# A change to a kernel

A Trainium2 kernel in raw Bass. Each change is traced through the code before it is run; then its result is given, and at the end why.

## The inputs

From the reference program:

~~~python
kernel_name = 'mk_decoder_postln_d4_seqx_r4_c4b520'
~~~

The reference program's inputs, by name, type and shape:

~~~text
x: float32 [8, 256, 256]
ctx_1024: float32 [8, 77, 256]
L0_attn_qkv_w: float32 [256, 768]
L0_attn_qkv_b: float32 [768]
L0_attn_w1_write: float32 [256, 64]
L0_attn_w2_write: float32 [256, 64]
L0_attn_w1_read: float32 [256, 64]
L0_attn_w2_read: float32 [256, 64]
L0_attn_kv_geo_w: float32 [256, 512]
L0_attn_out_w: float32 [256, 256]
L0_attn_out_b: float32 [256]
L0_attn_kv_gate: float32 []
L0_attn_mem_scale: float32 [16]
L0_attn_decay_logits: float32 [16]
L0_xattn_ln1_w: float32 [256]
L0_xattn_ln1_b: float32 [256]
L0_xattn_ln2_w: float32 [256]
L0_xattn_ln2_b: float32 [256]
L0_xattn_Wq: float32 [256, 1024]
L0_xattn_Wkv: float32 [256, 2048]
L0_xattn_Wo: float32 [1024, 256]
L0_ffn_router_w: float32 [256, 8]
L0_ffn_w1: float32 [8, 256, 256]
L0_ffn_w2: float32 [8, 256, 256]
L0_ffn_shared_gate_up: float32 [256, 512]
L0_ffn_shared_down: float32 [256, 256]
L0_ffn_shared_gate_w: float32 [256, 1]
L1_attn_Wq: float32 [256, 256]
L1_attn_bq: float32 [256]
L1_attn_Wk: float32 [256, 256]
L1_attn_bk: float32 [256]
L1_attn_Wv: float32 [256, 256]
L1_attn_bv: float32 [256]
L1_xattn_ln1_g: float32 [256]
L1_xattn_ln1_b: float32 [256]
L1_xattn_ln2_g: float32 [256]
L1_xattn_ln2_b: float32 [256]
L1_xattn_Wq: float32 [256, 1024]
L1_xattn_Wkv: float32 [256, 2048]
L1_xattn_Wo: float32 [1024, 256]
L1_ffn_expert_sel: float32 [16, 256]
L1_ffn_keys: float32 [16, 256, 64]
L1_ffn_values: float32 [16, 64, 256]
L1_ffn_route_scale: float32 [1]
L2_attn_Wq_w: float32 [256, 256]
L2_attn_Wq_b: float32 [256]
L2_attn_Wk_w: float32 [256, 256]
L2_attn_Wk_b: float32 [256]
L2_attn_Wv_w: float32 [256, 256]
L2_attn_Wv_b: float32 [256]
L2_attn_Wo_w: float32 [256, 256]
L2_attn_Wo_b: float32 [256]
L2_xattn_Wq: float32 [256, 256]
L2_xattn_bq: float32 [256]
L2_xattn_Wk: float32 [256, 256]
L2_xattn_bk: float32 [256]
L2_xattn_Wv: float32 [256, 256]
L2_xattn_bv: float32 [256]
L2_xattn_Wp: float32 [256, 256]
L2_xattn_bp: float32 [256]
L2_ffn_rhs: float32 [256, 256]
L3_attn_W_in: float32 [1024, 256]
L3_attn_b_in: float32 [1024]
L3_attn_W_gate: float32 [512, 256]
L3_attn_b_gate: float32 [512]
L3_attn_W_out: float32 [256, 512]
L3_attn_b_out: float32 [256]
L3_attn_A_log: float32 [512, 16]
L3_attn_B_mat: float32 [512, 16]
L3_attn_C_mat: float32 [512, 16]
L3_attn_D_vec: float32 [512]
L3_xattn_Wq: float32 [256, 256]
L3_xattn_bq: float32 [256]
L3_xattn_Wk: float32 [256, 256]
L3_xattn_bk: float32 [256]
L3_xattn_Wv: float32 [256, 256]
L3_xattn_bv: float32 [256]
L3_xattn_Wo: float32 [256, 256]
L3_xattn_bo: float32 [256]
L3_ffn_gate_w: float32 [256, 8]
L3_ffn_w1: float32 [8, 256, 1024]
L3_ffn_w2: float32 [8, 1024, 256]
~~~

## The kernel

This version passes the check below. Parts that the changes do not touch are left out, as marked.

~~~python
from collections import namedtuple
from contextlib import ExitStack
import numpy as np
import concourse.bass as bass
from concourse import mybir
F32 = mybir.dt.float32
BF16 = mybir.dt.bfloat16
I32 = mybir.dt.int32
U32 = mybir.dt.uint32
ALU = mybir.AluOpType
ACT = mybir.ActivationFunctionType
AX = mybir.AxisListType
P = 128
B = 8
T = 256
D = 256
C = D // P
TT = T // P
N = B * T
H = 16
# ... lines 21 to 23 left out
CTX = 77
EPS = 1e-5
MASKED = -1e30
BANK = 512
# ... lines 28 to 31 left out
XD = 64
XI = H * XD
# ... lines 34 to 47 left out
    at, out = 0, {}
# ... lines 49 to 78 left out
    at, n = table[name]
    v = image[:, at:at + n]
    return v.rearrange("p (c n) -> p c n", c=chunks) if chunks else v
def tail_dve(nc, S, dve, meanwhile=None):
# ... lines 83 to 86 left out
        last = nc.vector.bn_aggr(S.mv[:, tt, :], S.bst[:, tt, :])
# ... lines 88 to 95 left out
        last = nc.vector.tensor_scalar(S.yn[:, tt, :], S.ysb[:, tt, :], S.mv[:, tt, 0:1], S.rstd[:, tt:tt + 1],
                                       ALU.subtract, ALU.mult)
# ... lines 98 to 119 left out
def tail_act(nc, S, act, slot, b):
# ... lines 121 to 123 left out
    nc.scalar.activation(S.x_t[:, :, bass.ds(b * T, T)],
                         S.O[:, slot, :].rearrange("p (c t) -> p c t", c=C), ACT.Copy).then_inc(S.o_free[slot], 1)
def pool_residual(nc, S, pool, b, bias=None):
# ... lines 127 to 135 left out
def dve_output(nc, S, dve, slot, meanwhile=None):
# ... lines 137 to 161 left out
def settle(engine, mark, total):
    engine.wait_ge(mark, total)
    engine.sem_inc(mark, -total)
def context_keys(nc, S, k, t):
    wk = part(S.arena[k % 2], PACK[k], "wk", C)
    for at, n in ((0, BANK), (BANK, B * CTX - BANK)):
# ... lines 168 to 171 left out
def cross16(nc, S, k, scale, first):
    W, TB, M = S.arena[k % 2], PACK[k], S.marks
    used = sum(n for _, n in TB.values())
    NK = B * CTX
    with ExitStack() as ctx:
        def sb(name, shape, dt=F32):
            return ctx.enter_context(nc.sbuf_tensor(f"{name}_{k}", shape, dt))
        v2 = W[:, used:used + B * H * 32].rearrange("p (b h m) -> p b h m", b=B, h=H)
# ... lines 180 to 186 left out
        attn_t = sb("attn_t", [P, 2, C, T])
# ... lines 188 to 217 left out
        def _(pe):
# ... lines 219 to 228 left out
            def values(pair):
                if pair >= 2:
                    pe.wait_ge(M.v_sb, pair - 1)
# ... lines 232 to 236 left out
                last.then_inc(M.v_full, 1)
# ... lines 238 to 276 left out
            def product(b, t):
                pe.wait_ge(M.exp_done, 2 * b + t + 1)
                if t == 0:
                    if b == 0:
                        pe.wait_ge(M.v_sb, B // 2)
# ... lines 282 to 365 left out
        def _(act):
            bk_even, bk_odd = part(W, TB, "bk_even"), part(W, TB, "bk_odd")
            even, odd = part(S.const, CONST, "even"), part(S.const, CONST, "odd")
            def queries(b):
                act.wait_ge(M.q_full, b + 1)
                for t in range(C):
                    last = nc.scalar.activation(q_pad[:, b % 3, 2 * t, :], S_q[:, t * T:(t + 1) * T], ACT.Identity,
                                                bias=bq_s[:, t:t + 1], scale=scale)
                last.then_inc(M.q_sb, 1)
            def exps(b, t):
                act.wait_ge(M.st_full, 2 * b + t + 1)
                nc.scalar.activation(prob_t[0:CTX, t, :, :, :].rearrange("p j s q -> p (j s q)"),
                                     S.R[0:CTX, :, :].rearrange("p a n -> p (a n)"), ACT.Exp).then_inc(M.exp_done, 1)
            def maxima(b):
                act.wait_ge(M.neg_full, b + 1)
                nc.scalar.activation(neg_t[:], S_q[0:H, 0:T], ACT.Copy).then_inc(M.neg_sb, 1)
# ... lines 382 to 387 left out
            for t in range(C):
                act.wait_ge(M.k_full, t + 1)
                nc.scalar.activation(k_nat[:, t, :], S.R[:, t, 0:NK], ACT.Identity, bias=bk_odd[:, t:t + 1], scale=odd).then_inc(M.k_sb, 1)
# ... lines 391 to 413 left out
        def _(dve):
# ... lines 415 to 446 left out
            nc.vector.tensor_scalar(bq_s[:], part(W, TB, "bq"), scale, None, ALU.mult).then_inc(M.setup, 1)
# ... lines 448 to 452 left out
            def values(pair):
                dve.wait_ge(M.v_full, pair + 1)
                for s in range(2):
                    heads = S.O[0:CTX, pair % 2, :].rearrange("p (b g m) -> p b g m", b=2, m=32)[:, :, :, 16 * s:16 * s + 16]
                    bias = bv[0:CTX, :].rearrange("p (g m) -> p g m", m=32)[:, :, 16 * s:16 * s + 16]
                    for i in range(2):
                        last = nc.vector.tensor_tensor(v2[0:CTX, 2 * pair + i, s:H:2, 16 * s:16 * s + 16], heads[:, i, :, :], bias, ALU.add)
                last.then_inc(M.v_sb, 1)
# ... lines 461 to 506 left out
def causal16(nc, S, k, scale):
    W, TB, M = S.arena[k % 2], PACK[k], S.marks
    used = sum(n for _, n in TB.values())
    with ExitStack() as ctx:
# ... lines 511 to 515 left out
        v2 = sb("v2", [P, 2, TT, H, 32])
# ... lines 517 to 520 left out
        attn_t = sb("attn_t", [P, 2, C, T])
# ... lines 522 to 558 left out
        def _(pe):
# ... lines 560 to 577 left out
            def values(b):
# ... lines 579 to 584 left out
                last.then_inc(M.v_full, 1)
# ... lines 586 to 609 left out
            def maxima_transposed(b):
# ... lines 611 to 613 left out
                else:
                    pe.wait_ge(M.v_sb, b + 1)
# ... lines 616 to 638 left out
            def product(b, t, kt):
                if kt == 0:
                    pe.wait_ge(M.exp_done, 3 * b + t + 1)
                    if t == 0:
                        pe.wait_ge(M.v_sb, b + 1)
# ... lines 644 to 658 left out
            def output(b):
# ... lines 660 to 663 left out
                if b + 3 < B:
                    pe.wait_ge(M.v_sb, b + 4)
# ... lines 666 to 670 left out
            def transposed(b):
                pe.wait_ge(M.yn_ready, b + 1)
                if b + 4 < B:
                    pe.wait_ge(M.v_sb, b + 5)
# ... lines 675 to 751 left out
        def _(act):
            bk_even, bk_odd = part(W, TB, "bk_even"), part(W, TB, "bk_odd")
            even, odd = part(S.const, CONST, "even"), part(S.const, CONST, "odd")
            def keys(b):
# ... lines 756 to 760 left out
                for t in range(C):
                    last = nc.scalar.activation(k_pad[:, b % 3, 2 * t, :], S_q[:, t * T:(t + 1) * T], ACT.Identity,
                                                bias=bk_even[:, t:t + 1], scale=even)
                last.then_inc(M.k_sb, 1)
            def queries(b):
                act.wait_ge(M.q_full, b + 1)
                for t in range(C):
                    last = nc.scalar.activation(q_pad[:, b % 3, 2 * t, :], S_q[:, t * T:(t + 1) * T], ACT.Identity,
                                                bias=bq_s[:, t:t + 1], scale=scale)
# ... lines 770 to 773 left out
            def maxima(b):
                act.wait_ge(M.neg_full, b + 1)
                nc.scalar.activation(neg_t[:], S_y[0:H, 0:T], ACT.Copy).then_inc(M.neg_sb, 1)
# ... lines 777 to 807 left out
        def _(dve):
# ... lines 809 to 816 left out
            def values(b):
                dve.wait_ge(M.v_full, b + 1)
# ... lines 819 to 824 left out
                last.then_inc(M.v_sb, 1)
# ... lines 826 to 851 left out
            nc.vector.tensor_scalar(bq_s[:], part(W, TB, "bq"), scale, None, ALU.mult).then_inc(M.setup, 1)
# ... lines 853 to 899 left out
def block16(nc, S, k, scale):
    W, TB, M = S.arena[k % 2], PACK[k], S.marks
    used = sum(n for _, n in TB.values())
    with ExitStack() as ctx:
# ... lines 904 to 908 left out
        v2 = sb("v2", [P, 3, TT, H, 32])
# ... lines 910 to 913 left out
        attn_t = sb("attn_t", [P, 2, C, T])
# ... lines 915 to 942 left out
        def _(pe):
# ... lines 944 to 959 left out
            def values(b):
# ... lines 961 to 966 left out
                last.then_inc(M.v_full, 1)
# ... lines 968 to 998 left out
            def maxima_transposed(b):
# ... lines 1000 to 1004 left out
                else:
                    pe.wait_ge(M.v_sb, b + 1)
# ... lines 1007 to 1009 left out
            def product(b):
                pe.wait_ge(M.exp_done, b + 1)
                pe.wait_ge(M.v_sb, b + 1)
# ... lines 1013 to 1033 left out
            def output(b):
                pe.wait_ge(M.attn_ready, b + 1)
                if b + 3 < B:
                    pe.wait_ge(M.v_sb, b + 4)
# ... lines 1038 to 1098 left out
        def _(act):
            bk_even, bk_odd = part(W, TB, "bk_even"), part(W, TB, "bk_odd")
            even, odd = part(S.const, CONST, "even"), part(S.const, CONST, "odd")
            def keys(b):
# ... lines 1103 to 1107 left out
                for t in range(C):
                    last = nc.scalar.activation(k_pad[:, b % 3, 2 * t, :], S_q[:, t * T:(t + 1) * T], ACT.Identity,
                                                bias=bk_even[:, t:t + 1], scale=even)
                last.then_inc(M.k_sb, 1)
            def queries(b):
                act.wait_ge(M.q_full, b + 1)
                for t in range(C):
                    last = nc.scalar.activation(q_pad[:, b % 3, 2 * t, :], S_q[:, t * T:(t + 1) * T], ACT.Identity,
                                                bias=bq_s[:, t:t + 1], scale=scale)
# ... lines 1117 to 1121 left out
            def maxima(b):
                act.wait_ge(M.neg_full, b + 1)
                nc.scalar.activation(neg_t[:], S_y[0:H, 0:T], ACT.Copy).then_inc(M.neg_sb, 1)
# ... lines 1125 to 1149 left out
        def _(dve):
# ... lines 1151 to 1158 left out
            def values(b):
                dve.wait_ge(M.v_full, b + 1)
# ... lines 1161 to 1166 left out
                last.then_inc(M.v_sb, 1)
# ... lines 1168 to 1195 left out
            nc.vector.tensor_scalar(bq_s[:], part(W, TB, "bq"), scale, None, ALU.mult).then_inc(M.setup, 1)
# ... lines 1197 to 1230 left out
def geometry16(nc, S, k, scale):
    W, TB, M = S.arena[k % 2], PACK[k], S.marks
    spare = S.arena[(k + 1) % 2]
# ... lines 1234 to 1237 left out
        at = [(i, name) for i in range(-AHEAD, B + 4) for name, of in jobs.items() if 0 <= i + of < B]
# ... lines 1239 to 1242 left out
    with ExitStack() as ctx:
        def sb(name, shape, dt=F32):
            return ctx.enter_context(nc.sbuf_tensor(f"{name}_{k}", shape, dt))
        v2 = W[:, used:used + 4 * TT * H * 32].rearrange("p (b t h m) -> p b t h m", b=4, t=TT, h=H)
# ... lines 1247 to 1260 left out
        met = scratch(RT * T).rearrange("p (j t) -> p j t", j=RT)
# ... lines 1262 to 1272 left out
        attn_t = sb("attn_t", [P, 2, C, T])
# ... lines 1274 to 1312 left out
        def _(pe):
# ... lines 1314 to 1452 left out
            def product(b, t, kt):
                if kt == 0:
                    pe.wait_ge(M.exp_done, 3 * b + t + 1)
                    if t == 0:
                        pe.wait_ge(M.v_sb, b + 1)
# ... lines 1458 to 1553 left out
            settle(pe, M.v_sb, B)
# ... lines 1555 to 1565 left out
        def _(act):
# ... lines 1567 to 1574 left out
            def line_parts(i, w, tt):
                if (i, f"l{'wr'[w]}{tt}") in line_at:
                    line_full()
                    nc.scalar.activation(lines[:, tt, w, :], S_q[:, 0:384], ACT.Copy).then_inc(M.qb_done, 1)
            def geometric(i, tt):
                if tt == 0 and (i, "ng0") in mixed_at:
                    mixed_full()
                    nc.scalar.activation(geo[:, 0, :, :].rearrange("p a n -> p (a n)"), S_y, ACT.Copy).then_inc(M.yb_done, 1)
                if tt == 1 and (i, "ng1") in line_at:
                    line_full()
                    nc.scalar.activation(geo[:, 1, :, :].rearrange("p a n -> p (a n)"), S_q, ACT.Copy).then_inc(M.qb_done, 1)
            def memory(i):
                if (i, "mem") in mixed_at:
                    mixed_full()
                    nc.scalar.activation(gate.rearrange("p t h -> p (t h)"), S_y[:, 0:TT * H], ACT.Exp, scale=-1.0).then_inc(M.yb_done, 1)
            def keys(i):
                if (i, "kt") in mixed_at:
# ... lines 1592 to 1595 left out
                    for t in range(C):
                        nc.scalar.activation(k_nat[:, t, :], S_y[:, t * T:(t + 1) * T], ACT.Identity, bias=even, scale=odd)
                    for t in range(C):
                        last = nc.scalar.activation(k_pad[:, b % 3, 2 * t, :], S_y[:, t * T:(t + 1) * T], ACT.Identity, bias=odd, scale=even)
                    last.then_inc(M.yb_done, 1)
                    act.drain().then_inc(M.k_sb, 1)
            def queries(i):
                if (i, "q") in line_at:
                    line_full()
                    for t in range(C):
                        last = nc.scalar.activation(q_pad[:, (i + 1) % 3, 2 * t, :], S_q[:, t * T:(t + 1) * T], ACT.Identity,
                                                    bias=bq_s[:, t:t + 1], scale=scale)
# ... lines 1608 to 1612 left out
            def maxima(b):
                mixed_full()
                nc.scalar.activation(neg_t[:], S_y[0:H, 0:T], ACT.Copy).then_inc(M.yb_done, 1)
                act.drain().then_inc(M.neg_sb, 1)
            def transposed(b):
                mixed_full()
                y = S_y if b < B - 1 else S_q
                nc.scalar.activation(S.x_t[:, :, b * T:(b + 1) * T], y.rearrange("p (c t) -> p c t", c=C), ACT.Copy)\
                    .then_inc(M.yb_done, 1)
            act.wait_ge(S.weights_ready[k], 16)
            nc.scalar.activation(lam[:], part(W, TB, "decay"), ACT.Exp, scale=-1.0)
            nc.scalar.activation(lam_rows[:], part(W, TB, "decay_rows"), ACT.Exp, scale=-1.0).then_inc(M.lam_exp, 1)
# ... lines 1625 to 1650 left out
        def _(dve):
# ... lines 1652 to 1684 left out
            def gated(b):
# ... lines 1686 to 1697 left out
                for s in range(2):
                    for tt in range(TT):
                        last = nc.vector.tensor_tensor(
                            v2[:, b % 4, tt, s:H:2, 16 * s:16 * s + 16],
                            kv[:, tt, 1, :].rearrange("p (g m) -> p g m", m=32)[:, :, 16 * s:16 * s + 16],
                            geo[:, tt, 1, :].rearrange("p (g m) -> p g m", m=32)[:, :, 16 * s:16 * s + 16], ALU.add)
                last.then_inc(M.v_sb, 1)
# ... lines 1705 to 1712 left out
            def quotient(b):
# ... lines 1714 to 1716 left out
                nc.vector.tensor_tensor(attn_t[:, b % 2, :, :].rearrange("p c t -> p (c t)"), S_num, rec[:], ALU.mult)\
# ... lines 1718 to 1739 left out
            nc.vector.tensor_scalar(bq_s[:], part(W, TB, "bq"), scale, None, ALU.mult).then_inc(M.setup, 1)
            nc.vector.memset(ones2[:], 0.0)
            nc.vector.memset(v2, 0.0)
# ... lines 1743 to 1789 left out
        def _(pool):
# ... lines 1791 to 1810 left out
            for i in range(-AHEAD, B + 3):
# ... lines 1812 to 1816 left out
                    nc.gpsimd.tensor_tensor(rstd[:, b % 2, :], rstd[:, b % 2, :], part(S.const, CONST, "neg_half")[:, 0:TT], ALU.pow)\
                        .then_inc(M.rstd_ready, 1)
                if i + 2 < B:
                    features(i + 2)
                if 0 <= b and b + 2 < B:
# ... lines 1822 to 1843 stand in the diff
        if b < 0:
            return 0
        at = PERCEIVER_JOBS.index(name)
        return job_at[b, at // 3, at % 3] + 1
    with ExitStack() as ctx:
        def sb(name, shape, dt=F32):
            return ctx.enter_context(nc.sbuf_tensor(f"{name}_{k}", shape, dt))
        q_t = [spare[:, 0:HP * T].rearrange("p (h t) -> p h t", h=HP), sb("q_t", [P, HP, T])[:]]
        at = HP * T
        k_t = [spare[:, at:at + HP * XK].rearrange("p (h n) -> p h n", h=HP), sb("k_t", [P, HP, XK])[:]]
        at += HP * XK
        v = [spare[:, at:at + 3 * XI].rearrange("p (c n) -> p c n", c=3), sb("v", [P, 3, XI])[:]]
        at += 3 * XI
# ... lines 1857 to 1862 stand in the diff
        keys_in = sb("keys_in", [P, 2, C, XK])
        prob = sb("prob", [P, 2, 2, XK])
        prob_t = sb("prob_t", [P, 2, 2, 3, T])
        neg_max = sb("neg_max", [P, 2, 2])
        den = sb("den", [P, 2, 2])
        rec = sb("rec", [P, 2, 2])
        attn_t = sb("attn_t", [P, 2, HP, T])
        lst = sb("lst", [P, TT, 6])
# ... lines 1871 to 1882 stand in the diff
        def _(pe):
            wq, wkv, wo = part(W, TB, "wq", C), part(W, TB, "wkv", C), part(W, TB, "wo", XI // P)
            def job(name, b, bank):
                keys = keys_in[:, b % 2, :, :]
                i = int(name[1:]) if name[1:].isdigit() else 0
                if name == "lat":
                    pe.wait_ge(M.lat_ready, b + 1)
                    for tt in range(TT):
                        for c in range(C):
                            last = nc.tensor.transpose(bank[:, (c * TT + tt) * P:(c * TT + tt + 1) * P], lat[:, tt, c * P:(c + 1) * P], S.ident)
                elif name[0] == "q":
                    for h in range(2):
                        for c in range(C):
# ... lines 1896 to 1903 stand in the diff
                elif name[0] == "v":
                    kc, n, first = KC[i // 2]
# ... lines 1906 to 1911 stand in the diff
                    n = LC[i][1]
                    for c in range(C):
                        last = nc.tensor.transpose(bank[:, c * P:c * P + n], ctx_n[0:n, i, c * P:(c + 1) * P], S.ident[0:n, 0:n])
                elif name[0] == "o":
                    pe.wait_ge(M.attn_ready, HP * (b + 1))
                    for c in range(HP):
                        last = nc.tensor.matmul(bank[:, 0:D], attn_t[:, b % 2, c, i * P:(i + 1) * P], wo[:, c, :],
                                                start=(c == 0), stop=(c == HP - 1))
                else:
                    pe.wait_ge(M.yn_ready, b + 1)
                    for c in range(C):
# ... lines 1923 to 1929 stand in the diff
                    n = job_at[b, hp, slot]
                    if n >= 1:
                        pe.wait_ge(M.x_done, n)
                    job(name, of, S_x)
            def scores(g):
                b, u = g // U, g % U
                hp, qt = u // TT, u % TT
                if u == 0:
                    if b == 0:
                        pe.wait_ge(M.first_done, len(FIRST))
                    else:
                        pe.wait_ge(M.x_done, jobs_until(b - 1, "k7"))
# ... lines 1942 to 1954 left out
                        last = nc.tensor.transpose(S.T[0:n, i, kc * P:(kc + 1) * P], prob[:, g % 2, i, first:first + n], S.ident)
                last.then_inc(M.t_full, 1)
            def product(m):
                b, hp = m // HP, m % HP
                pe.wait_ge(M.pt_dve, 2 * m + 2)
# ... lines 1960 to 1969 stand in the diff
                                                prob_t[0:n, m % 2, i, kc, :], start=(kc == 0), stop=(kc == len(KC) - 1), skip_group_check=True)
# ... lines 1971 to 1979 stand in the diff
                job(name, 0, S.O[:, n % 2, :])
            for m in range(B * HP + 1):
                b, hp = m // HP, m % HP
                if m < B * HP:
# ... lines 1984 to 1988 left out
                if m < B * HP:
                    transposes(2 * m)
                beside(b, hp, 1)
                if m < B * HP:
                    transposes(2 * m + 1)
                beside(b, hp, 2)
            for hp in range(1, HP):
                for slot in range(3):
                    if list(jobs(B, hp))[slot] in (("o0", B - 1), ("tail", B - 1)):
# ... lines 1998 to 2000 left out
            settle(pe, M.first_done, len(FIRST))
            settle(pe, M.cnt_sb, 1)
            if contexts:
                settle(pe, M.cn_ready, 1)
            settle(pe, M.x_done, len(steady))
            settle(pe, M.lat_ready, B)
            settle(pe, M.pt_dve, B * U)
            settle(pe, M.pt_act, B * U)
            settle(pe, M.rec_ready, B * U)
# ... lines 2010 to 2015 stand in the diff
            done = [0]
            ctx_w, ctx_b, lat_w, lat_b = (part(W, TB, name) for name in ("ctx_w", "ctx_b", "lat_w", "lat_b"))
            def context(b):
                for c in range(C):
                    last = nc.scalar.activation(keys_in[:, b % 2, c, 0:CTX], S.ctx_hat[:, c, b * CTX:(b + 1) * CTX], ACT.Identity,
                                                bias=ctx_b[:, c:c + 1], scale=ctx_w[:, c:c + 1])
                return last
            def job(name, b, bank, mark):
                i = int(name[1:]) if name[1:].isdigit() else 0
                if name == "lat" and b >= 1:
                    context(b)
                done[0] += 1
                act.wait_ge(M.xa_full, done[0])
                if name == "lat":
                    for c in range(C):
                        last = nc.scalar.activation(keys_in[:, b % 2, c, CTX:XK], bank[:, c * T:(c + 1) * T], ACT.Identity,
                                                    bias=lat_b[:, c:c + 1], scale=lat_w[:, c:c + 1])
                elif name[0] == "q":
                    last = nc.scalar.activation(q_t[b % 2][:, 2 * i:2 * i + 2, :].rearrange("p h t -> p (h t)"), bank, ACT.Copy, scale=XD ** -0.5)
# ... lines 2035 to 2040 stand in the diff
                                                bank[:, 0:2 * P].rearrange("p (c t) -> p c t", c=C)[:, :, 0:n], ACT.Copy)
                else:
                    last = nc.scalar.activation(S.x_t[:, :, b * T:(b + 1) * T], bank.rearrange("p (c t) -> p c t", c=C), ACT.Copy)
                last.then_inc(mark, 1)
            def beside(b, hp, slot):
                if (b, hp, slot) in job_at:
                    name, of = list(jobs(b, hp))[slot]
                    if name[0] in ACT_JOBS:
                        job(name, of, S_x, M.x_done)
            def exps(g):
                act.wait_ge(M.max_done, g + 1)
                for i in range(2):
                    last = nc.scalar.activation(prob[:, g % 2, i, :], S.R[:, g % 2, i * BANK:i * BANK + XK], ACT.Exp,
                                                bias=neg_max[:, g % 2, i:i + 1], accum_out=den[:, g % 2, i:i + 1])
                last.then_inc(M.exp_done, 1)
            def evacuate(g):
                m, qt = g // TT, g % TT
                act.wait_ge(M.t_full, g + 1)
                nc.scalar.activation(prob_t[:, m % 2, 1, :, qt * P:(qt + 1) * P],
# ... lines 2060 to 2069 stand in the diff
                if m < B * HP:
                    exps(2 * m)
                    exps(2 * m + 1)
                beside(b, hp, 0)
                if m < B * HP:
                    evacuate(2 * m)
                beside(b, hp, 1)
                if m < B * HP:
                    evacuate(2 * m + 1)
                beside(b, hp, 2)
            for hp in range(1, HP):
                for slot in range(3):
                    beside(B, hp, slot)
            settle(act, M.xa_full, done[0])
            settle(act, M.max_done, B * U)
        @block.vector
        def _(dve):
            done = [0]
            def job(name, b, bank, mark):
# ... lines 2089 to 2095 stand in the diff
                    dve.drain()
                    nc.vector.bn_stats(S.bst[:, i, :], S.ysb[:, i, :])
                    if i == TT - 1:
                        dve.drain()
                        for tt in range(TT):
                            last = nc.vector.bn_aggr(S.mv[:, tt, :], S.bst[:, tt, :])
                        last.then_inc(M.ln_stat, 1)
            def beside(b, hp, slot):
                if (b, hp, slot) in job_at:
                    name, of = list(jobs(b, hp))[slot]
                    if name[0] not in ACT_JOBS:
                        job(name, of, S_x, M.x_done)
# ... lines 2108 to 2122 left out
            def attended(m):
                b, hp = m // HP, m % HP
                dve.wait_ge(M.o_full, m + 1)
                nc.vector.tensor_copy(attn_t[:, b % 2, hp, :], S_o[:, 0:T]).then_inc(M.attn_ready, 1)
                if m == HP * (B - 1) - 1:
# ... lines 2128 to 2135 left out
            def latents(b):
                dve.wait_ge(M.lat_rstd, b + 1)
                for tt in range(TT):
                    last = nc.vector.tensor_scalar(lat[:, tt, :], S.x_nat[:, b * TT + tt, :], lmv[:, tt, 0:1], lrs[:, tt:tt + 1],
# ... lines 2140 to 2151 left out
            if contexts:
                nc.vector.memset(cmv[:], 1.0)
                dve.wait_ge(M.c_in, 16 * len(LC))
                for t, n in LC:
                    nc.vector.bn_stats(cst[0:n, t, :], ctx_n[0:n, t, :])
                dve.drain()
                for t, n in LC:
                    last = nc.vector.bn_aggr(cmv[0:n, t, :], cst[0:n, t, :])
                last.then_inc(M.c_stat, 1)
            latent_statistics(1)
            if contexts:
                dve.wait_ge(M.c_rstd, 1)
                for t, n in LC:
                    last = nc.vector.tensor_scalar(ctx_n[0:n, t, :], ctx_n[0:n, t, :], cmv[0:n, t, 0:1], crs[0:n, t:t + 1],
# ... lines 2166 to 2172 stand in the diff
            for m in range(B * HP + 1):
                b, hp = m // HP, m % HP
                if m < B * HP:
                    maxima(2 * m)
                    maxima(2 * m + 1)
                if m >= 1:
                    attended(m - 1)
                if m < B * HP:
# ... lines 2181 to 2183 left out
                if m < B * HP:
                    evacuate(2 * m)
                beside(b, hp, 1)
                if m < B * HP:
# ... lines 2188 to 2199 left out
            if contexts:
                settle(dve, M.c_in, 16 * len(LC))
                settle(dve, M.c_rstd, 1)
            settle(dve, M.xd_full, done[0])
            settle(dve, M.s_full, B * U)
            settle(dve, M.o_full, B * HP)
# ... lines 2206 to 2208 left out
        def _(pool):
# ... lines 2210 to 2221 left out
            if contexts:
# ... lines 2223 to 2225 left out
                nc.gpsimd.tensor_tensor(crs[:], crs[:], neg_half[:, 0:len(LC)], ALU.pow).then_inc(M.c_rstd, 1)
            latent_rstd(1)
            for m in range(B * HP):
                b, hp = m // HP, m % HP
# ... lines 2230 to 2234 left out
            if contexts:
# ... lines 2236 to 2250 left out
        last = nc.tensor.transpose(S.O[:, 0, i * P:(i + 1) * P], logits_t[:, i * P:(i + 1) * P], S.ident)
    last.then_inc(S.q_full, 1)
def act_logits(nc, S, act, logits_t):
    act.wait_ge(S.logits_full, 1)
    act.sem_inc(S.logits_full, -1)
    nc.scalar.activation(logits_t[:], S.T[:, 0, :], ACT.Copy).then_inc(S.logits_sb, 1)
# ... lines 2257 to 2260 left out
def dve_top(nc, S, dve, gate, prob, top, index, index_f, pick, n, experts):
# ... lines 2262 to 2265 left out
    for tt in range(NT):
        nc.vector.max_index(index[:, tt, :], top[:, tt, :], prob[:, tt, :])
    dve.drain()
    nc.vector.tensor_copy(index_f[:], index[:])
# ... lines 2270 to 2286 left out
def moe_silu(nc, S, k):
    W, TB = S.arena[k % 2], PACK[k]
# ... lines 2289 to 2296 left out
    w1_at, w2_at = TB["w1"][0], TB["w2"][0]
    plane = W[:, 0:J * D].rearrange("p (j t d) -> p j t d", j=K2, t=NT)
    with ExitStack() as ctx:
# ... lines 2300 to 2305 left out
        index = sb("index", [P, NT, 8], U32)
# ... lines 2307 to 2350 left out
        def _(sp):
# ... lines 2352 to 2360 left out
            for mark, n in ((G.x_rows, 16), (G.picked, 1), (G.counted, 1), (G.placed, 4), (G.tabled, 1), (G.rows_known, 1),
                            (G.experts_known, 1), (G.xt_full, NS), (G.xt_sb, NS), (G.hid_full, NS), (G.hid_sb, NS), (G.ht_full, NS),
                            (G.ht_sb, NS), (G.out_full, NS), (G.ye_sb, NS)):
                sp.sem_inc(mark, -n)
            settle(sp, G.past_all, 4)
            for mark, n in ((G.sh_gate_full, B), (G.sh_up_full, B), (G.sh_gate_sb, B), (G.sh_up_sb, B), (G.sh_prod, B), (G.sh_out_full, B),
                            (G.sh_scaled, EARLY), (G.sh_added, B), (G.weighed, 4), (G.joined, 4), (G.stat, 4), (G.rstd_ready, 4),
                            (G.normed, 4), (G.xt_new, B), (G.xt_done, B)):
                sp.sem_inc(mark, -n)
# ... lines 2370 to 2372 left out
        def _(pe):
# ... lines 2374 to 2390 left out
            def sh_out(b):
# ... lines 2392 to 2394 left out
                elif b > EARLY:
# ... lines 2396 to 2433 left out
            def rows_in(t):
# ... lines 2435 to 2437 left out
                elif t == 1:
# ... lines 2439 to 2505 left out
        def _(act):
# ... lines 2507 to 2517 left out
            def sh_up(b):
                act.wait_ge(G.sh_up_full, b + 1)
                nc.scalar.activation(up[:], S.R[:, 1, 0:FC * T], ACT.Copy).then_inc(G.sh_up_sb, 1)
            def sh_out(b):
# ... lines 2522 to 2525 left out
                for tt in range(TT):
                    last = nc.scalar.activation(scaled[:, tt, :], S.T[:, 1, tt * D:(tt + 1) * D], ACT.Copy,
                                                scale=shared_gate[:, b * TT + tt:b * TT + tt + 1])
# ... lines 2529 to 2794 left out
def moe_relu(nc, S, k):
    W, TB, M = S.arena[k % 2], PACK[k], S.marks
# ... lines 2797 to 2799 left out
    with ExitStack() as ctx:
# ... lines 2801 to 2804 left out
        index = sb("index", [P, NT, 8], U32)
# ... lines 2806 to 2901 left out
        def _(act):
# ... lines 2903 to 2905 left out
            nc.scalar.activation(prob[:], prob[:], ACT.Exp, scale=-1.0).then_inc(S.p_ready, 1)
            for j, bank in enumerate(banks):
                act.wait_ge(M.k_full, j + 1)
                nc.scalar.activation(gate_t[:, j * BANK:(j + 1) * BANK], bank[0:64, :], ACT.Copy).then_inc(M.k_sb, 1)
            settle(act, M.k_full, len(banks))
            def spread(b, half):
# ... lines 2912 to 2914 left out
                nc.scalar.activation(gates[:, half, :, :], S.T[:], ACT.Copy).then_inc(M.kg_ready, 1)
# ... lines 2916 to 3020 left out
def int8_product(nc, S, k):
    W, TB, M = S.arena[k % 2], PACK[k], S.marks
    with ExitStack() as ctx:
# ... lines 3024 to 3096 left out
        def _(act):
            def rows(b):
# ... lines 3099 to 3101 left out
                nc.scalar.activation(rows_q[:, b % 2, :, :].rearrange("p c t -> p (c t)"), S.T[:, b % 2, :], ACT.Identity,
                                     bias=unround[:, 0:1]).then_inc(M.rows_ready, 1)
# ... lines 3104 to 3109 left out
            nc.scalar.activation(rhs_q[:].rearrange("p c n -> p (c n)"), S.O[:, 0, :], ACT.Copy).then_inc(M.k_sb, 1)
# ... lines 3111 to 3203 left out
def selective_scan(nc, S, k):
    W, TB, M = S.arena[k % 2], PACK[k], S.marks
    spare = S.arena[(k + 1) % 2]
    used = sum(n for _, n in TB.values())
    CT, NS, DEEP, HELD, PAIR = 4, 16, 6, 10, 2
    UNITS = B // PAIR * CT
    STEPS = UNITS * NS
    with ExitStack() as ctx:
# ... lines 3212 to 3231 left out
        def of(name, ct):
# ... lines 3233 to 3244 left out
        def _(pe):
# ... lines 3246 to 3259 left out
            def inputs(i):
                if i >= 1:
                    pe.wait_ge(M.x_done, i)
                project(i, "wx", S_x, M.qd_full)
            def skipped(i):
                if i >= 2:
                    pe.wait_ge(M.prod_done, i - 1)
                pe.wait_ge(M.x_done, i + 1)
# ... lines 3268 to 3351 left out
        def _(act):
            def deltas(i):
                act.wait_ge(M.qa_full, 2 * i + 1)
                nc.scalar.activation(delta[:, i % 2, :], S_d, ACT.Relu, bias=of("bd", i % CT)).then_inc(M.d_done, 1)
            def inputs(i):
                act.wait_ge(M.qd_full, i + 1)
                nc.scalar.activation(xp[:, i % 2, :], S_x, ACT.Identity, bias=of("bx", i % CT)).then_inc(M.x_done, 1)
            def gates(i):
                act.wait_ge(M.qa_full, 2 * i + 2)
                nc.scalar.activation(gated[:, i % 3, :], S_d, ACT.Tanh, bias=half_bg[:, i % CT, :], scale=0.5).then_inc(M.g_done, 1)
            def decays(i, n):
# ... lines 3363 to 3365 left out
                nc.scalar.activation(decay[:, q % DEEP, :].rearrange("p (b t) -> p b t", b=PAIR)[:, :, 1:T],
                                     delta[:, i % 2, :].rearrange("p (b t) -> p b t", b=PAIR)[:, :, 1:T], ACT.Exp,
                                     scale=neg_a[:, i % CT, n:n + 1]).then_inc(M.exp_done, 1)
# ... lines 3369 to 3372 left out
            def odd_part(i):
                act.wait_ge(M.odd_full, i + 1)
                nc.scalar.activation(odd[:], sums(i, 1), ACT.Copy).then_inc(M.odd_sb, 1)
# ... lines 3376 to 3418 left out
        def _(dve):
            def weighted(i):
                dve.wait_ge(M.d_done, i + 1)
                dve.wait_ge(M.x_done, i + 1)
# ... lines 3423 to 3500 left out
def moe_capacity(nc, S, k, out):
    W, TB, M = S.arena[k % 2], PACK[k], S.marks
    FC = F3 // P
# ... lines 3504 to 3506 left out
    spare = S.arena[(k + 1) % 2]
# ... lines 3508 to 3510 left out
    with ExitStack() as ctx:
# ... lines 3512 to 3543 left out
        w1 = sb("w1", [P, 2, C, F3])
        w2 = sb("w2", [P, 2, FC, D])
# ... lines 3546 to 3551 left out
        def _(sp):
            def weights(e, s):
                sp.dma_start(w1[:, s, :, :], S.w1_dram[e * P:(e + 1) * P, :].rearrange("p (c f) -> p c f", c=C)).then_inc(S.ew_ready[s], 16)
                sp.dma_start(w2[:, s, :, :], S.w2_dram[e * P:(e + 1) * P, :].rearrange("p (c f) -> p c f", c=FC)).then_inc(S.ew_ready[s], 16)
# ... lines 3556 to 3574 left out
        def _(pe):
# ... lines 3576 to 3588 left out
            nc.tensor.matmul(S.O[:, 1, 0:NT * E3], tri, flat, start=True, stop=True).then_inc(S.v_full, 1)
# ... lines 3590 to 3598 left out
            last.then_inc(S.v_full, 1)
# ... lines 3600 to 3606 left out
            last.then_inc(S.v_full, 1)
# ... lines 3608 to 3690 left out
        def _(act):
# ... lines 3692 to 3695 left out
            def transposes():
                for c in range(C):
                    act.wait_ge(S.at_full, 1)
                    act.sem_inc(S.at_full, -1)
                    nc.scalar.activation(xe_t[:, c, :], S.T[:, c, 0:CAP], ACT.Copy).then_inc(S.t_free[c], 1)
            transposes()
            for e in range(E3):
# ... lines 3703 to 3710 left out
                if e == 0:
                    settle(act, M.rstd_ready, 1)
                    for tt in range(HALF, NT):
                        last = nc.scalar.activation(y[:, tt, :], S.x_nat[:, tt, :], ACT.Identity, bias=shift[:, tt:tt + 1], scale=rstd[:, tt:tt + 1])
# ... lines 3715 to 3719 left out
                for h in range(2):
                    third = S.O[:, 1, 0:P] if e < E3 - 1 else S.T[:, 0, 0:P]
                    last = nc.scalar.activation(ye[0:HB, s, 2, h * P:(h + 1) * P], third[h * HB:(h + 1) * HB, :], ACT.Copy)
# ... lines 3723 to 3725 left out
        def _(dve):
# ... lines 3727 to 3754 left out
            dve.wait_ge(S.v_full, 1)
            dve.sem_inc(S.v_full, -1)
# ... lines 3757 to 3792 left out
            dve.wait_ge(S.v_full, 1)
            dve.sem_inc(S.v_full, -1)
# ... lines 3795 to 3801 left out
            dve.wait_ge(S.v_full, 1)
            dve.sem_inc(S.v_full, -1)
# ... lines 3804 to 3926 left out
def decoder(nc, dram, layers=range(12)):
    with ExitStack() as ctx:
        S = Shared()
# ... lines 3930 to 3935 left out
        S.max_ready = sem("max_ready")
        S.p_ready = sem("p_ready")
        S.o_full = sem("o_full")
        S.q_full = sem("q_full")
        S.logits_full = sem("logits_full")
        S.logits_sb = sem("logits_sb")
        S.v_full = sem("v_full")
        S.v_full_act = sem("v_full_act")
        S.h_full = sem("h_full")
        S.h_full_up = sem("h_full_up")
        S.y_full = sem("y_full")
        S.at_full = sem("at_full")
        S.yt_full = sem("yt_full")
        S.ln_stat = sem("ln_stat")
        S.ln_rstd = sem("ln_rstd")
        S.yn_ready_pe = sem("yn_ready_pe")
        S.yn_ready_pool = sem("yn_ready_pool")
        S.yn_free = sem("yn_free")
        S.x_ready = sem("x_ready")
        S.xres_ready = sem("xres_ready")
        S.xres_free = sem("xres_free")
        S.xc_ready = sem("xc_ready")
        S.xc_free = sem("xc_free")
        S.setup_act = sem("setup_act")
        S.setup_dve = sem("setup_dve")
        S.hid_free = sem("hid_free")
        S.h_ready = sem("h_ready")
        S.sg_ready = sem("sg_ready")
        S.sh_ready = sem("sh_ready")
        S.to_ready = sem("to_ready")
        S.scattered = sem("scattered")
        S.ye_free = sem("ye_free")
        S.ye_ready = sem("ye_ready")
        S.out_stored = sem("out_stored")
        S.r_free = sems("r_free")
        S.t_free = sems("t_free")
        S.o_free = sems("o_free")
        S.ew_ready = sems("ew_ready")
        S.ew_free = sems("ew_free")
        S.fetched = sems("fetched", 4)
        S.sent = sems("sent")
        S.rows_fetched = sems("rows_fetched", 8)
        S.rows_sent = sems("rows_sent", 6)
        S.xe_free = sems("xe_free")
        S.weights_ready = sems("weights_ready", len(PACK))
        S.marks = Marks(*[sem(f"a_{name}") for name in Marks._fields])
        loaded = ctx.enter_context(nc.semaphore("loaded"))
        set_up = ctx.enter_context(nc.semaphore("set_up"))
        S.x_nat = sb("x_nat", [P, B * TT, D])
        S.x_pad = sb("x_t", [P, C, N + 1])
        S.x_t = S.x_pad[:, :, 0:N]
        S.ctx_t = sb("ctx_t", [P, C, B * CTX])
        S.ctx_hat = sb("ctx_hat", [P, C, B * CTX])
        S.const = sb("const", [P, sum(n for _, n in CONST.values())])
        S.masks = sb("masks", [P, 3, P], BF16)
        ident_b = sb("ident_b", [P, P], BF16)
        S.arena = [sb(f"arena{i}", [P, W_COLS]) for i in range(2)]
        S.xc = sb("xc", [P, C, 1 + T])
        S.xres = sb("xres", [P, TT, D])
        S.ysb = sb("ysb", [P, TT, D])
        S.yn = sb("yn", [P, TT, D])
        S.bst = sb("bst", [P, TT, 6])
        S.mv = sb("mv", [P, TT, 2])
        S.rstd = sb("rstd", [P, TT])
        S.ident = part(S.const, CONST, "ident")
        S.ident_b = ident_b[:]
        S.R = ctx.enter_context(nc.psum_tensor("R", [P, 2, 2 * BANK], F32))
        S.T = ctx.enter_context(nc.psum_tensor("T", [P, 2, BANK], F32))
        S.O = ctx.enter_context(nc.psum_tensor("O", [P, 2, BANK], F32))
# ... lines 4005 to 4010 stand in the diff
            def _(sp):
                sp.dma_start(S.x_t[:], dram["x_t"].rearrange("(c p) n -> p c n", p=P)).then_inc(loaded, 16)
                sp.dma_start(S.const[:], dram["const"]).then_inc(loaded, 16)
                prefetch(nc, S, sp, layers[0])
# ... lines 4015 to 4056 left out
def pack_inputs(i):
# ... lines 4058 to 4071 left out
    def mha(wq, bq, wk, bk, wv, bv, wo=None, bo=None):
        none = np.zeros((D, D), f)
        return [mat(wq), mat(wk), mat(wv), mat(none if wo is None else wo), cols(bq), cols(bk), rep(bv),
                rep(np.zeros(D, f) if bo is None else bo),
                np.where(even, cols(bk), 1.0), np.where(even, 1.0, cols(bk))]
    def xatt(p, w1, b1, w2, b2):
        return [mat(i[p + "Wq"]), mat(i[p + "Wkv"]), mat(i[p + "Wo"]), cols(i[w1]), cols(i[b1]), cols(i[w2]), cols(i[b2])]
# ... lines 4079 to 4099 left out
    row, to = np.arange(P)[:, None], np.arange(8 * P)[None, :]
# ... lines 4101 to 4120 left out
    x, c = np.asarray(i["x"]).reshape(N, D), np.asarray(i["ctx_1024"]).reshape(B * CTX, D)
# ... lines 4122 to 4131 left out
    arrays |= {"x": x, "x_t": x.T, "ctx": c, "ctx_t": c.T, "const": const,
               "w1": np.concatenate([mat(e) for e in np.asarray(i["L3_ffn_w1"])], 0),
               "w2": np.concatenate([mat(e) for e in np.asarray(i["L3_ffn_w2"])], 0)}
    return {n: np.ascontiguousarray(v, dtype=f) for n, v in arrays.items()}
def kernel(**inputs):
# ... lines 4137 to 4140 left out
    dram = {n: nc.dram_tensor(f"{n}_dram", a.shape, F32, kind="ExternalInput").ap() for n, a in arrays.items()}
    dram["out"] = nc.dram_tensor("out_dram", (N, D), F32, kind="ExternalOutput").ap()
# ... lines 4143 to 4145 left out
~~~

## The check

Each version is built for the chip and then run in the instruction-level simulator with its race detector on. The run must end, and the outputs must be finite and agree with the reference within bounds. A version can fail by a data race, a semaphore race, a deadlock, NaN or inf, wrong values, a read of memory that it has not written, or a refusal by the build. The simulator fills memory that was never written with NaN and refuses most reads of bytes that still belong to an earlier tile.

## Change 1, to the kernel above

~~~diff
--- before.py
+++ after.py
@@ -1822,22 +1822,25 @@
                     residual(b + 2)
             settle(pool, M.line_ready, B)
             settle(pool, M.ln_stat, B)
-PERCEIVER_JOBS = ("v3", "v5", "lat", "o0", "q0", None, "o1", "q1", None, "q2", "k0", "k1", "q3", "k2", "tail",
-                  "v0", "k3", "k4", "v1", "k5", "k6", "v2", "k7", "v4")
+PERCEIVER_JOBS = ("v3", "lat", None, "o0", "q0", None, "o1", "q1", None, "q2", "k0", "k1", "q3", "k2", "tail",
+                  "v0", "k3", "k4", "v1", "k5", "k6", "v2", "k7", None)
 def perceiver(nc, S, k, contexts):
     W, TB, M = S.arena[k % 2], PACK[k], S.marks
     spare = S.arena[(k + 1) % 2]
     HP = H // 2
     U = TT * HP
     KC = [(0, P, CTX), (1, P, CTX + P), (2, CTX, 0)]
+    NC = B * CTX
     LC = [(t, min(P, B * CTX - t * P)) for t in range(-(-B * CTX // P))]
     ACT_JOBS = ("l", "q", "v", "t")
+    DVE_W = ("w1", "w3", "w5", "w7", "w9")
     def jobs(b, hp):
         for name in PERCEIVER_JOBS[3 * hp:3 * hp + 3]:
-            of = None if name is None else b - 1 if name[0] in "ot" else b if name in ("v3", "v5") else b + 1
+            of = None if name is None else b - 1 if name[0] in "ot" else b if name == "v3" else b + 1
             yield (name, of) if of is not None and 0 <= of < B else None
     FIRST = ("lat", "q0", "q1", "q2", "q3") + (("c0", "c1", "c2", "c3", "c4") if contexts else ()) + (
-        "k0", "k1", "k2", "k3", "k4", "k5", "k6", "k7", "v0", "v1", "v2", "v4")
+        "w0", "w1", "w2", "w3", "w4", "w5", "w6", "w7", "w8", "w9",
+        "k0", "k1", "k2", "k3", "k4", "k5", "k6", "k7", "v0", "v1", "v2")
     steady = [(b, hp, i) for b in range(B + 1) for hp in range(HP) for i, job in enumerate(jobs(b, hp)) if job]
     job_at = {slot: n for n, slot in enumerate(steady)}
     def jobs_until(b, name):
@@ -1857,6 +1860,7 @@
         lat = spare[:, at:at + TT * D].rearrange("p (t d) -> p t d", t=TT)
         at += TT * D
         ctx_n = spare[:, at:at + len(LC) * D].rearrange("p (t d) -> p t d", d=D)
+        ctx_s = spare[:, at:at + C * NC].rearrange("p (c n) -> p c n", c=C)
         cst = sb("cst", [P, len(LC), 6])
         cmv = sb("cmv", [P, len(LC), 2])
         crs = sb("crs", [P, len(LC)])
@@ -1871,12 +1875,26 @@
         lmv = sb("lmv", [P, TT, 2])
         lrs = sb("lrs", [P, TT])
         S_o, S_x = S.O[:, 0, :], S.O[:, 1, :]
+        early_attn = attn_t[:].rearrange("p a h t -> p (a h t)")
+        ctx_v = [v[1][:, t, :] for t in range(3)] + [early_attn[:, t * XI:(t + 1) * XI] for t in range(2)]
         block = ctx.enter_context(nc.Block())
+        def ctx_v_done(t):
+            return FIRST.index(f"w{2 * t + 1}") + 1
         @block.sync
         def _(sp):
             if contexts:
                 for t, n in LC:
                     sp.dma_start(ctx_n[0:n, t, :], S.ctx_dram[t * P:t * P + n, :]).then_inc(M.c_in, 16)
+            for t, n in LC:
+                sp.wait_ge(M.first_done, ctx_v_done(t))
+                sp.dma_start(S.v_dram[t * P:t * P + n, :], ctx_v[t][0:n, :]).then_inc(M.v_full, 16)
+            sp.wait_ge(M.v_full, 16 * len(LC))
+            for b in range(B):
+                if b >= 1:
+                    sp.wait_ge(M.v_sb, 16 * b)
+                if b >= 2:
+                    sp.wait_ge(M.o_full, HP * (b - 1))
+                sp.dma_start(v[b % 2][0:CTX, 2, :], S.v_dram[b * CTX:(b + 1) * CTX, :]).then_inc(M.v_sb, 16)
             settle(sp, M.spare_free, 1)
             prefetch(nc, S, sp, k + 1)
         @block.tensor
@@ -1896,8 +1914,6 @@
                             last = nc.tensor.matmul(bank[:, h * T:(h + 1) * T], wq[:, c, (2 * i + h) * P:(2 * i + h + 1) * P],
                                                     keys[:, c, CTX:XK], start=(c == 0), stop=(c == C - 1))
                 elif name[0] == "k":
-                    if b == 0:
-                        pe.wait_ge(M.cnt_sb, 1)
                     for c in range(C):
                         last = nc.tensor.matmul(bank[:, 0:XK], wkv[:, c, i * P:(i + 1) * P], keys[:, c, :],
                                                 start=(c == 0), stop=(c == C - 1))
@@ -1906,6 +1922,13 @@
                     for c in range(C):
                         last = nc.tensor.matmul(bank[0:n, :], keys[:, c, first:first + n],
                                                 wkv[:, c, XI + i % 2 * BANK:XI + (i % 2 + 1) * BANK],
+                                                start=(c == 0), stop=(c == C - 1))
+                elif name[0] == "w":
+                    t, n = LC[i // 2]
+                    if i == 0:
+                        pe.wait_ge(M.cnt_sb, 1)
+                    for c in range(C):
+                        last = nc.tensor.matmul(bank[0:n, :], ctx_s[:, c, t * P:t * P + n], wkv[:, c, XI + i % 2 * BANK:XI + (i % 2 + 1) * BANK],
                                                 start=(c == 0), stop=(c == C - 1))
                 elif name[0] == "c":
                     pe.wait_ge(M.cn_ready, 1)
@@ -1923,7 +1946,7 @@
                         for tt in range(TT):
                             last = nc.tensor.transpose(bank[:, (c * TT + tt) * P:(c * TT + tt + 1) * P],
                                                        S.x_nat[:, b * TT + tt, c * P:(c + 1) * P], S.ident)
-                last.then_inc(M.xa_full if name[0] in ACT_JOBS + ("c",) else M.xd_full, 1)
+                last.then_inc(M.xd_full if name in DVE_W or name[0] in "ko" else M.xa_full, 1)
             def beside(b, hp, slot):
                 if (b, hp, slot) in job_at:
                     name, of = list(jobs(b, hp))[slot]
@@ -1960,10 +1983,12 @@
                 pe.wait_ge(M.pt_act, 2 * m + 2)
                 if m >= 1:
                     pe.wait_ge(M.attn_ready, m)
-                if hp == 0 and b >= 1:
-                    pe.wait_ge(M.x_done, jobs_until(b - 1, "v4"))
+                if hp == 0:
+                    pe.wait_ge(M.v_sb, 16 * (b + 1))
+                    if b >= 1:
+                        pe.wait_ge(M.x_done, jobs_until(b - 1, "v2"))
                 if hp == HP // 2:
-                    pe.wait_ge(M.x_done, jobs_until(b, "v5"))
+                    pe.wait_ge(M.x_done, jobs_until(b, "v3"))
                 for kc, n, first in KC:
                     for i in range(2):
                         last = nc.tensor.matmul(S_o[XD * i:XD * (i + 1), 0:T], v[b % 2][0:n, kc, (2 * hp + i) * XD:(2 * hp + i + 1) * XD],
@@ -1971,9 +1996,9 @@
                 last.then_inc(M.o_full, 1)
             pe.wait_ge(S.weights_ready[k], 16)
             for n, name in enumerate(FIRST):
-                if name in ("lat", "k0"):
+                if name in ("lat", "w0"):
                     keep_warm(nc, S, S.R[:, 0, 0:BANK], 4 if name == "lat" else 2)
-                if name in ("q0", "k0", "k1", "v0", "v1"):
+                if name in ("q0", "w0", "w1", "w2", "k0", "k1", "v0", "v1"):
                     pe.wait_ge(M.first_done, n)
                 elif n >= 2:
                     pe.wait_ge(M.first_done, n - 1)
@@ -2010,6 +2035,7 @@
             settle(pe, M.attn_ready, B * HP)
             pe.sem_inc(M.t_full, -B * U)
             settle(pe, M.exp_done, B * U)
+            settle(pe, M.v_sb, 16 * B)
             settle(pe, M.yn_ready, B)
         @block.scalar
         def _(act):
@@ -2035,6 +2061,9 @@
                 elif name[0] == "v":
                     kc, n, first = KC[i // 2]
                     last = nc.scalar.activation(v[b % 2][0:n, kc, i % 2 * BANK:(i % 2 + 1) * BANK], bank[0:n, :], ACT.Copy)
+                elif name[0] == "w":
+                    t, n = LC[i // 2]
+                    last = nc.scalar.activation(ctx_v[t][0:n, i % 2 * BANK:(i % 2 + 1) * BANK], bank[0:n, :], ACT.Copy)
                 elif name[0] == "c":
                     t, n = LC[i]
                     last = nc.scalar.activation(S.ctx_hat[:, :, t * P:t * P + n],
@@ -2060,10 +2089,14 @@
                                      S.T[:, 1, 0:3 * P].rearrange("p (c q) -> p c q", c=3), ACT.Copy).then_inc(M.pt_act, 1)
             act.wait_ge(S.weights_ready[k], 16)
             for n, name in enumerate(FIRST):
-                if name == "k0":
+                if name == "w0":
                     act.drain()
+                    if contexts:
+                        act.wait_ge(M.first_done, n)
+                    for c in range(C):
+                        nc.scalar.activation(ctx_s[:, c, :], S.ctx_hat[:, c, :], ACT.Identity, bias=ctx_b[:, c:c + 1], scale=ctx_w[:, c:c + 1])
                     context(0).then_inc(M.cnt_sb, 1)
-                if name[0] in ACT_JOBS + ("c",):
+                if name[0] not in "ko" and name not in DVE_W:
                     job(name, 0, S.O[:, n % 2, :], M.first_done)
             for m in range(B * HP + 1):
                 b, hp = m // HP, m % HP
@@ -2089,7 +2122,10 @@
                 i = int(name[1:]) if name[1:].isdigit() else 0
                 done[0] += 1
                 dve.wait_ge(M.xd_full, done[0])
-                if name[0] == "k":
+                if name[0] == "w":
+                    t, n = LC[i // 2]
+                    nc.vector.tensor_copy(ctx_v[t][0:n, i % 2 * BANK:(i % 2 + 1) * BANK], bank[0:n, :]).then_inc(mark, 1)
+                elif name[0] == "k":
                     nc.vector.tensor_copy(k_t[b % 2][:, i, :], bank[:, 0:XK]).then_inc(mark, 1)
                 else:
                     nc.vector.tensor_tensor(S.ysb[:, i, :], bank[:, 0:D], S.x_nat[:, b * TT + i, :], ALU.add).then_inc(mark, 1)
@@ -2166,7 +2202,7 @@
                                                    ALU.subtract, ALU.mult)
                 last.then_inc(M.cn_ready, 1)
             for n, name in enumerate(FIRST):
-                if name[0] == "k":
+                if name[0] == "k" or name in DVE_W:
                     job(name, 0, S.O[:, n % 2, :], M.first_done)
             dve.wait_ge(M.first_done, 1)
             latents(1)
@@ -4005,6 +4041,7 @@
         S.packs = [dram[f"pack{i}"] for i in range(len(PACK))]
         S.ctx_dram, S.w1_dram, S.w2_dram = dram["ctx"], dram["w1"], dram["w2"]
         S.xe_dram = nc.dram_tensor("slots_in", (E3 * CAP + N, D), F32, kind="Internal").ap()
+        S.v_dram = nc.dram_tensor("context_values", (B * CTX, XI), F32, kind="Internal").ap()
         S.planes = nc.dram_tensor("planes", (2 * N, D), F32, kind="Internal").ap()
         with nc.Block() as block:
             @block.sync
~~~

### Trace

1. Hunks in order.
   - Hunk 1: v4/v5 leave `PERCEIVER_JOBS`. `NC`, `DVE_W` = w1, w3, w5, w7, w9 and ten "w" jobs in `FIRST` are added.
   - Hunk 2: `ctx_s` is laid over `ctx_n` in the spare arena.
   - Hunk 3: `ctx_v` aliases `v[1]` and `attn_t`. Sync stores to `S.v_dram` and reloads, with `M.first_done`, `M.v_full`, `M.v_sb` and `M.o_full`.
   - Hunks 4 to 6: PE loses the `cnt_sb` wait at k0 and gains it at w0, gains the w matmuls, and changes the `xa_full`/`xd_full` choice.
   - Hunk 7: `product` waits on `v_sb`, v2 and v3.
   - Hunk 8: the `FIRST` loop's wait list becomes q0, w0, w1, w2, k0, k1, v0, v1.
   - Hunk 9: `settle(pe, M.v_sb, 16 * B)`.
   - Hunks 10 and 11: ACT copies w jobs and fills `ctx_s`.
   - Hunks 12 and 13: DVE copies the `DVE_W` jobs.
   - Hunk 14: `S.v_dram` is a DRAM tensor of 616 x 1024.

2. Shapes. `B * CTX` = 616, so `LC` has five pieces, four of 128 and one of 104. Each w matmul has K=128, M=n and 512 columns, one bank of `S.O`. w8 and w9 have n=104. `ctx_v` has five slots: three of 1024 columns in `v[1]`, two in `attn_t`, whose per-partition size is 2·8·256 = 4096. `ctx_s` needs 2·616 = 1232 columns where `ctx_n` held 5·256 = 1280. Everything fits.

3. Is `ctx_n` still read when `ctx_s` overwrites it? With contexts, ACT runs `act.wait_ge(M.first_done, n)` with n=10. This covers lat, q0-q3 and c0-c4, all ACT jobs, so every transpose of `ctx_n` has been evacuated. `ctx_hat` was written by those c jobs and the `act.drain()` precedes. PE reads `ctx_s` after `cnt_sb`, incremented by the later `context(0)` on ACT; the fills are earlier on that same queue. This place holds.

4. Who fills the context rows of `v`? `KC` chunk 2 is `(2, CTX, 0)`, columns 0 to 76 of the keys. The sync loop loads `v[b % 2][0:CTX, 2, :]` from rows `b * CTX`. For b=0 the load follows `v_full` >= 80, all five stores landed in full, so no intermediate DMA count is used. For b=1 it waits `v_sb` >= 16. For b=2 it waits 32 and `o_full` >= 8, so products 0..7 of sample 0 have read `v[0]`. For b=7 it waits 112 and `o_full` >= 48. Only one load is in flight per count, and the last brings `v_sb` to 128, which PE waits for in `product` and then settles.

5. Can an ACT "v" job overwrite `v[1]` while a store still reads it? The first such job is v0 of sample 1, at hp=5. PE issues it after `product(0)`, which waits `v_sb` >= 16, hence behind `v_full` >= 80. `attended(0)` writes `attn_t` only after `o_full`, which also follows. Both aliases close there.

6. Now the `FIRST` loop. With contexts the indices are lat 0, q0-q3 1-4, c0-c4 5-9, w0-w9 10-19, k0 20. The bank is `S.O[:, n % 2, :]`. Before the change each consecutive run of jobs sat on one consumer engine, and `pe.wait_ge(M.first_done, n - 1)` counted one engine's in-order completions, with full waits at k0, k1, v0, v1 where the engine switches. The w jobs alternate: even on ACT, odd on DVE. Does `n - 1` still identify job n-2?
   - w0 (n=10), w1 (11) and w2 (12): full waits, so w1 is evacuated before w2 is issued.
   - w3 (n=13): waits 12, already met. Now w2 (bank 0, ACT) and w3 (bank 1, DVE) are both outstanding with `first_done` at 12.
   - w4 (n=14, bank 0): waits `first_done` >= 13. The 13th increment can come from ACT's copy of w2 or from DVE's copy of w3.

7. Does something else order w2's copy before w3's? ACT waits `xa_full` and DVE waits `xd_full`, two separate counters incremented by PE. The DVE code for w3 is a plain `tensor_copy` followed by `.then_inc(mark, 1)`, with no wait on ACT. The Trainium skill's architecture page says engines have their own instruction streams and synchronize only through semaphores. So nothing orders the two increments. If DVE finishes first, PE begins w4 in bank 0 while ACT still reads w2 there, and the PSUM page names such an access a bank collision. The wait is satisfiable by different increments on different schedules.

8. The pattern recurs: w5 waits 14, w6 waits 15, and so on to w9. The sync waits share it: `ctx_v_done(1)` = 14, yet 14 can be reached by w3 and w4 with w2's copy unfinished only if w4 was let through early; that is again ambiguous, since the increments come from two engines. `ctx_v_done(0)` = 12 is sound, because w2 was gated on it. At k0 the full wait of 20 restores certainty, and k1 and v0, v1 likewise.

9. Is `M.v_full` cleared? Sync waits `16 * len(LC)` = 80 and no printed line of `perceiver` subtracts it, whereas `v_sb` gets `settle(pe, M.v_sb, 16 * B)`. Lines 2236 to 2250 are not shown, but no `v_full` reset is among the changed lines, and the count of 80 is new. A later layer waiting `dve.wait_ge(M.v_full, b + 1)`, or a second `perceiver`, would then be let through by old increments. The layer order is not shown. If met, this comes after the `FIRST` loop of the first perceiver.

10. `first_done` and `o_full` clears: PE's settle of `first_done` comes after all products, which need every sync load, so sync's waits are past. DVE's settle of `o_full` needs 64, and product 56 needs the load for b=7, issued after sync's last `o_full` wait. No fault there.

11. Weighing: the first fault met is the wait of w4 on `first_done` >= 13, which an increment from ACT or from DVE can satisfy. It is present on every build whatever the timing. The likely timing (ACT starts first) would give right values, so wrong numbers are less likely than a detector report, and a bank overlap is only its consequence. The leftover `v_full` count is a second semaphore fault, met later. The forecast is a semaphore race.

Verdict before the run: it fails with a semaphore race (chance of passing: 10 in 100).

### Result

The version failed with a semaphore race.

~~~text
SemaphoreRace: DVE (I-7055) increments semaphore 210:a_first_done from 13 to 14 and is not ordered after PE (I-3294)'s wait for it >= 13, which can be met by Activation (I-6194) (incremented it to 13) and also by this update: on hardware the wait may pass after either.
~~~

## Trying a fix

Steps 6 to 8 found it: w4's wait for 13 is PE's I-3294, w2's copy the Activation update to 13, w3's copy DVE's update to 14. Every w job needs the full count, which mends sync's waits too. Step 9's uncleared `M.v_full` is settled by its waiter.

~~~diff
--- before.py
+++ after.py
@@ -1889,5 +1889,5 @@
                 sp.wait_ge(M.first_done, ctx_v_done(t))
                 sp.dma_start(S.v_dram[t * P:t * P + n, :], ctx_v[t][0:n, :]).then_inc(M.v_full, 16)
-            sp.wait_ge(M.v_full, 16 * len(LC))
+            settle(sp, M.v_full, 16 * len(LC))
             for b in range(B):
                 if b >= 1:
@@ -1999,5 +1999,5 @@
                 if name in ("lat", "w0"):
                     keep_warm(nc, S, S.R[:, 0, 0:BANK], 4 if name == "lat" else 2)
-                if name in ("q0", "w0", "w1", "w2", "k0", "k1", "v0", "v1"):
+                if name[0] == "w" or name in ("q0", "k0", "k1", "v0", "v1"):
                     pe.wait_ge(M.first_done, n)
                 elif n >= 2:
~~~

With full waits, w3 is issued only after w2's increment, so `first_done` rises in job order through w9; k0 already waits for all. Sync's counts 12, 14, 16, 18 and 20 then name finished copies. Sync alone waits on `M.v_full`, and subtracting 80 after all five stores leaves it clear. The main risk is a fault that this race hid, or an unseen line that also handles `v_full`; a pass is likely. Chance of passing: 83 in 100.

The patched version passed the check.

The run confirms that both edits together pass; neither was tested alone, and the patched version was not run on a chip. The patch cures the race but adds more order than bank reuse needs: each w job waits for the other bank's copy too, so the ACT and DVE copies of w jobs can no longer overlap. The try's sentence that every w job needs the full count is therefore too strong: by the printed code, full waits at w4, w6 and w8, added to those at w0, w1 and w2, would leave none of these waits ambiguous, sync's included; that version was not run. "Sync alone waits on `M.v_full`" holds only for the printed perceiver lines: `cross16` has `dve.wait_ge(M.v_full, pair + 1)`. The settle rested partly on left-out lines.

## Why change 1 failed

An increment that a wait did not count is safe when ordered after the wait, or after the increments it counted; DVE's increment for w3 was ordered after neither PE's wait nor ACT's increment for w2. Before the change, one engine's queue order supplied this within each run of jobs.

A run on a chip could go wrong: if DVE finishes first, PE can write the bank while ACT still reads it, which the Trainium skill's PSUM page says raises `PSUM_COLLISION` and mostly gives the reader wrong data. This was not run.

The trace in hindsight. The forecast was right; steps 6 and 7 decided it. Step 8 misnames one case: ACT copies w2 before w4 on one in-order queue, so w3 and w4 cannot make 14 with w2's copy unfinished. w2 and w4 can make it with w3's copy unfinished, and w4 need not be let through early for that, so sync's wait for 14 is still ambiguous. The result settles the doubt of step 11 between a detector report and wrong numbers. The recurrence in step 8 fits the code, but the report names one wait only. The 80 left in `M.v_full` in step 9, which step 11 calls a fault outright, is cleared in the patched version; whether it alone would have failed was not run, and step 9 rested partly on left-out lines and an unshown layer order. Step 5's order of PE jobs also leans on partly unprinted loop lines.

To carry over. When a change alternates a job list between two engines that increment one semaphore, list for each counted wait which engines' increments can be outstanding at that count; a wait for n-1 identifies job n-2 only while every increment that it does not count is ordered after the wait or after the increments that it counts, as when one in-order engine supplies them all.
